# A change to a kernel

A Trainium2 kernel in raw Bass. Each change is traced through the code before it is run; then its result is given, and at the end why.

## The inputs

The reference program's inputs, by name, type and shape:

~~~text
x: float32 [16, 64, 512]
ctx_4096: float32 [16, 64, 512]
pos_BxS2: int32 [16, 64]
mask_BxSxS2_ik0: int32 [16, 64, 64]
L0_attn_w_attn: float32 [512, 1536]
L0_attn_b_attn: float32 [1536]
L0_attn_w_proj: float32 [512, 512]
L0_attn_b_proj: float32 [512]
L0_xattn_Wq: float32 [512, 4096]
L0_xattn_Wk: float32 [512, 1024]
L0_xattn_Wv: float32 [512, 1024]
L0_xattn_Wo: float32 [4096, 512]
L0_ffn_base_W: float32 [512, 512]
L0_ffn_router_W: float32 [8, 512]
L0_ffn_lora_A: float32 [8, 512, 16]
L0_ffn_lora_B: float32 [8, 16, 512]
L1_attn_wq: float32 [4096, 512]
L1_attn_wk: float32 [1024, 512]
L1_attn_wv: float32 [1024, 512]
L1_attn_wo: float32 [512, 4096]
L1_xattn_Wq: float32 [512, 512]
L1_xattn_bq: float32 [512]
L1_xattn_Wk: float32 [512, 512]
L1_xattn_bk: float32 [512]
L1_ffn_gate_q: int32 [1376, 512]
L1_ffn_gate_scale: float32 [1376]
L1_ffn_gate_A: float32 [512, 32]
L1_ffn_gate_B: float32 [32, 1376]
L1_ffn_up_q: int32 [1376, 512]
L1_ffn_up_scale: float32 [1376]
L1_ffn_up_A: float32 [512, 32]
L1_ffn_up_B: float32 [32, 1376]
L1_ffn_down_q: int32 [512, 1376]
L1_ffn_down_scale: float32 [512]
L1_ffn_down_A: float32 [1376, 32]
L1_ffn_down_B: float32 [32, 512]
~~~

## The kernel

This version passes the check below. Parts that the changes do not touch are left out, as marked.

~~~python
import math
from contextlib import ExitStack
import concourse.bass as bass
import numpy as np
from concourse import mybir
F32 = mybir.dt.float32
F32R = mybir.dt.float32r
I32 = mybir.dt.int32
U32 = mybir.dt.uint32
ALU = mybir.AluOpType
ACT = mybir.ActivationFunctionType
AXX = mybir.AxisListType.X
P = 128
B, S, D = 16, 64, 512
TOK = B * S
NT = TOK // P
KC = D // P
HALF = TOK // 2
NH, HD = 32, 128
KVH = 8
GROUP = NH // KVH
NPAIR = KVH // 2
A_HD = D // NH
WINDOW = S + TOK + S
EXPERTS, RANK = 8, 16
INNER, LR_RANK = 1376, 32
NI = -(-INNER // P)
# ... lines 28 to 32 left out
NRAW = 2
def f32(ap):
    return ap.bitcast(F32)
def build_program(nc, io):
    ctx = ExitStack()
    def sb(stack, name, shape, dt=F32):
        return stack.enter_context(nc.sbuf_tensor("sb_" + name, shape, dt))
    def sem(name):
        return ctx.enter_context(nc.semaphore(name))
    xtok = sb(ctx, "xtok", [P, NT, D])
    xT = [sb(ctx, f"xT{i}", [P, KC, TOK], F32R) for i in range(2)]
    ident = sb(ctx, "ident", [P, P])
    zero = sb(ctx, "zero", [P, 1])
    raw = [sb(ctx, f"raw{i}", [P, BLK]) for i in range(NRAW)]
    bankA = [ctx.enter_context(nc.psum_tensor(f"bankA{i}", [P, 512], F32)) for i in range(2)]
    bankT = [ctx.enter_context(nc.psum_tensor(f"bankT{i}", [P, 512], F32)) for i in range(2)]
    bankY = [ctx.enter_context(nc.psum_tensor(f"bankY{i}", [P, 512], F32)) for i in range(2)]
    bankO = ctx.enter_context(nc.psum_tensor("bankO", [P, 2, 512], F32))
# ... lines 51 to 53 left out
        for i, (dst, src) in enumerate(sources):
# ... lines 55 to 59 left out
    def product(out, pairs, start=True, stop=True):
        for i, (lhs, rhs) in enumerate(pairs):
            last = nc.tensor.matmul(out, lhs, rhs, start=start and i == 0, stop=stop and i == len(pairs) - 1)
        return last
    def three(lhs, rhs):
        return [(lhs[0], rhs[0]), (lhs[0], rhs[1]), (lhs[1], rhs[0])]
    def window(kt, b, *lead):
        at = S + b * S - (S if b % 2 == 0 else 0)
        return kt[(*lead, slice(at, at + P))]
# ... lines 69 to 76 left out
    def ln_roots(act, n, g):
        first, end = LN_GROUPS[g]
        act.wait_ge(ln_mean, n * NT + end)
        nc.scalar.activation(rstd[:, first:end], moments[:, first:end, 1], ACT.Sqrt, bias=epsilon[:]).then_inc(ln_sqrt, 1)
# ... lines 81 to 95 left out
    def ln_follow(dve, n, t, early=0):
# ... lines 97 to 109 left out
    def ln_low_parts(dve, n):
        for t in range(NT):
            dve.wait_ge(ln_high, n * NT + t + 1)
            nc.vector.tensor_tensor(xT[1][:, :, t * P:(t + 1) * P], ln_banks[t % 4][:].rearrange("p (k c) -> p k c", k=KC),
                                    f32(xT[0][:, :, t * P:(t + 1) * P]), ALU.subtract).then_inc(ln_low, 1)
    def ln_high_parts(act, n):
        for t in range(NT):
            act.wait_ge(ln_tr, n * NT + t + 1)
            nc.scalar.activation(xT[0][:, :, t * P:(t + 1) * P],
                                 ln_banks[t % 4][:].rearrange("p (k c) -> p k c", k=KC), ACT.Copy).then_inc(ln_high, 1)
    def ln_tensor(pe, n):
        for t in range(NT):
# ... lines 122 to 124 left out
            for k in range(KC):
                done = nc.tensor.transpose(ln_banks[t % 4][:, k * P:(k + 1) * P], xtok[:, t, k * P:(k + 1) * P], ident[:])
            done.then_inc(ln_tr, 1)
    raw_small = [raw[0][:, i * FB:(i + 1) * FB] for i in range(NRAW)]
    def store(sp, n):
        for t in range(NT):
            wait_normalised(sp, n, t)
            sp.dma_start(io["out"][:, t, :], xtok[:, t, :]).then_inc(out_done, 16)
        sp.wait_ge(out_done, NT * 16)
    cmem = ExitStack()
    cT = [sb(cmem, f"cT{i}", [P, KC, TOK], F32R) for i in range(2)]
    def softmax_stages(tag):
        return {k: sem(f"{tag}_{k}") for k in ("masked", "max", "sub", "exp", "sum", "inv", "prob")}
    def in_turns(*steps):
# ... lines 139 to 185 stand in the diff
        blocks += [(io["wp"][:, i * BLK:(i + 1) * BLK], [w[:, i * BLK:(i + 1) * BLK] for w in flat(wbig)]) for i in range(2)]
# ... lines 187 to 194 stand in the diff
                for n, (src, dst) in enumerate(blocks):
                    if n >= KC + NRAW:
                        sp.wait_ge(w_low, n - NRAW + 1)
                    sp.dma_start(ring[n], src).then_inc(v_raw[n] if n < KC else w_raw[n % NRAW], 16)
# ... lines 199 to 208 stand in the diff
            def _(pool):
                nc.gpsimd.memset(zero[:], 0.0).then_inc(zeroed, 1)
                nc.gpsimd.memset(epsilon[:], EPS).then_inc(zeroed, 1)
                pool.wait_ge(zeroed, 2)
                for n, (_, dst) in enumerate(blocks):
                    if n < KC:
                        pool.wait_ge(v_raw[n], 16)
                    else:
                        pool.wait_ge(w_raw[n % NRAW], 16 * ((n - KC) // NRAW + 1))
                    if KC + 2 <= n < 3 * KC:
                        c, a = (n - KC) // 2, (n - KC) % 2
                        pool.wait_ge(a_ready, banks_before(c - 1, 3 + a))
                    high_part(dst[0], ring[n]).then_inc(w_high, 1)
# ... lines 222 to 231 stand in the diff
                pool.wait_ge(clamped, 1)
                pool.wait_ge(a_ready, banks_before(KC, 0))
                for t in range(NT):
                    nc.gpsimd.indirect_dma_start(out=table_rows[:, t, :], out_offset=None, in_=io["rope"],
                                                 in_offset=bass.IndirectOffsetOnAxis(ap=row[:, t:t + 1], axis=0)).then_inc(gathered, 16)
            @block.tensor
            def _(pe):
                for k in range(KC):
                    pe.wait_ge(w_low, k + 1)
                    pe.wait_ge(in_low, k + 1)
                    for t in range(NT):
                        done = product(vbank[t], three([w[:, k, t * P:(t + 1) * P] for w in xT], [w[:, k, :] for w in wbig]), start=k == 0, stop=k == KC - 1)
                        if k == KC - 1:
                            done.then_inc(a_ready, 1)
                def project(c, i, chunks):
                    a, h = i % 2, i // 2
                    if 0 in chunks:
# ... lines 249 to 453 stand in the diff
    def slot_banks(u, final):
        banks = []
        if u + 2 < SLOTS or not final:
            banks.append(("S", u + 2))
        if u in VALUES_AT and not final:
            banks.append(("V", VALUES_AT[u]))
        if u + 6 < SLOTS or not final:
# ... lines 461 to 466 left out
    START = [("V", n) for n in range(4)] + [("K", n) for n in range(4)] + [("Q", n) for n in range(4)] + [("Q", 4), ("S", 0), ("S", 1), ("Q", 5)]
    TURN = [x for u in range(SLOTS) for x in slot_banks(u, False)]
# ... lines 469 to 498 left out
    def grouped_attention(tag, norm, first, source, rope, following):
        w_raw, st, w_high, w_low, padded, a_ready, swapped, roped, turned, qk_done, v_done, \
            t_ready, pt_done, o_ready, o_high, o_low, wo_used, y_ready, y_done = group_sems
        final = first + NPAIR - 1
        with ExitStack() as mem:
# ... lines 504 to 511 left out
            kt = sb(mem, f"{tag}kt", [P, 2, WINDOW])
            V = sb(mem, f"{tag}V", [P, NT, 2 * HD])
            sc = [sb(mem, f"{tag}sc{i}", [P, 2, 2, S]) for i in range(4)]
            pt = [sb(mem, f"{tag}pt{i}", [P, GROUP * S]) for i in range(2)]
            oT = [[sb(mem, f"{tag}oT{i}{p}", [P, GROUP, 2, S], F32R) for p in range(2)] for i in range(2)]
            mx = sb(mem, f"{tag}mx", [P, 2, 4]); sm = sb(mem, f"{tag}sm", [P, 2, 4]); ri = sb(mem, f"{tag}ri", [P, 2, 4])
# ... lines 518 to 526 left out
            dst = {"k": [w[:].rearrange("p h k n -> p (h k n)") for w in wk], "v": [w[:].rearrange("p k n -> p (k n)") for w in wv]}
# ... lines 528 to 535 left out
            with nc.Block() as block:
                @block.sync
                def _(sp):
# ... lines 539 to 542 left out
                    def load(part):
                        for n in range(len(part.blocks)):
                            at = part.weights + n
# ... lines 546 to 548 left out
                            src = io["w_attn"][at] if part.order is not TURN else io["w_attn"][bass.ds(at, 1)].rearrange("a p c -> p (a c)")
# ... lines 550 to 554 left out
                    def split(part):
                        for n, name in enumerate(part.blocks):
                            if part.order is not START:
                                if name == "o0":
                                    pool.wait_ge(wo_used, part.it * 2 + 1)
                                elif name == "o1":
                                    pool.wait_ge(y_done, part.it * SLOTS + 2)
                                elif name == "o2":
                                    pool.wait_ge(wo_used, part.it * 2 + 2)
                                elif name == "o3":
                                    pool.wait_ge(y_done, part.it * SLOTS + NT + 2)
                                else:
                                    used = {"q0": ("Q", 5), "q1": ("Q", 7), "k": ("Q", 5), "v": ("Q", 5), "q2": ("Q", 13), "q3": ("Q", 15)}[name]
                                    pool.wait_ge(a_ready, part.bank(used) + 1)
                            pool.wait_ge(w_raw[n % 2], (part.weights + n - n % 2) * 8 + 16)
                            high_part(dst[name][0], raw[n % 2][:]).then_inc(w_high, 1)
                            pool.wait_ge(w_high, part.weights + n + 1)
                            nc.gpsimd.tensor_tensor(dst[name][1], raw[n % 2][:], f32(dst[name][0]), ALU.subtract).then_inc(w_low, 1)
                            if part.order is START and name == "k":
                                nc.gpsimd.memset(kt[:], 0.0).then_inc(padded, 1)
# ... lines 575 to 608 left out
                            tiles = {"V": 2 * n + 2, "K": NT // 2 * (n % 2 + 1), "Q": NT // 2 * (n // 4 + 1), "S": NT // 2}[kind]
# ... lines 610 to 639 left out
                    def output(part, u):
                        if u % NT == 0:
                            pe.wait_ge(w_low, part.block("o3" if u else "o1"))
                        pe.wait_ge(o_low, part.unit(u) + 2)
                        pe.wait_ge(y_done, part.unit(u) + 1)
                        pairs = [x for h in range(GROUP) for x in three([o[:, h].rearrange("p b q -> p (b q)") for o in oT[u % 2]], [w[:, h, :] for w in wo])]
                        if u % NT == NT - 1:
                            product(bankY[u % 2][:], pairs[:len(pairs) // 2], stop=False).then_inc(wo_used, 1)
                            product(bankY[u % 2][:], pairs[len(pairs) // 2:], start=False).then_inc(y_ready, 1)
                        else:
                            product(bankY[u % 2][:], pairs).then_inc(y_ready, 1)
# ... lines 651 to 705 left out
                    def values(part, n):
                        act.wait_ge(a_ready, part.bank(("V", n)) + 1)
                        i = n % 4 * 2
                        nc.scalar.activation(V[:, i:i + 2, :].rearrange("p t n -> p (t n)"), bankA[part.buffer(("V", n))][:], ACT.Copy).then_inc(v_done, 1)
                    def exp(part, u):
                        act.wait_ge(st["sub"], part.unit(u) + 1)
                        flat = sc[u % 4][:].rearrange("p a b k -> p (a b k)")
                        nc.scalar.activation(flat, flat, ACT.Exp, scale=HD ** -0.5).then_inc(st["exp"], 1)
# ... lines 714 to 779 left out
                    def front(part, u):
                        s3 = sc[u % 4][:].rearrange("p a b k -> p a (b k)")
                        s4 = sc[u % 4][:].rearrange("p a b k -> p (a b) k")
                        dve.wait_ge(a_ready, part.bank(("S", u)) + 1)
                        nc.vector.tensor_tensor(s3, bankA[part.buffer(("S", u))][:].rearrange("p (a c) -> p a c", a=2)[:, :, S:S + P],
                                                bound_of(u).unsqueeze(1).to_broadcast([P, 2, P]), ALU.min).then_inc(st["masked"], 1)
                        yield
                        dve.wait_ge(st["masked"], part.unit(u) + 1)
                        nc.vector.tensor_reduce(mx[:, u % 2, :], s4, AXX, ALU.max).then_inc(st["max"], 1)
                        yield
                        dve.wait_ge(st["max"], part.unit(u) + 1)
                        nc.vector.tensor_tensor(s4, s4, mx[:, u % 2, :].unsqueeze(2).to_broadcast([P, 4, S]), ALU.subtract).then_inc(st["sub"], 1)
                    def back(part, u):
                        s4 = sc[u % 4][:].rearrange("p a b k -> p (a b) k")
                        dve.wait_ge(st["exp"], part.unit(u) + 1)
                        nc.vector.tensor_reduce(sm[:, u % 2, :], s4, AXX, ALU.add).then_inc(st["sum"], 1)
                        yield
                        dve.wait_ge(st["sum"], part.unit(u) + 1)
                        nc.vector.reciprocal(ri[:, u % 2, :], sm[:, u % 2, :]).then_inc(st["inv"], 1)
                        yield
                        dve.wait_ge(st["inv"], part.unit(u) + 1)
                        nc.vector.tensor_tensor(s4, s4, ri[:, u % 2, :].unsqueeze(2).to_broadcast([P, 4, S]), ALU.mult).then_inc(st["prob"], 1)
                    def residual(part, u):
                        t = u % NT
                        dve.wait_ge(y_ready, part.unit(u) + 1)
                        nc.vector.tensor_tensor(xtok[:, t, :], xtok[:, t, :], bankY[u % 2][:], ALU.add).then_inc(y_done, 1)
                        if part.final and u >= NT:
                            dve.wait_ge(y_done, part.unit(u) + 3)
                            ln_follow(dve, norm + 1, t)
# ... lines 809 to 842 left out
        src = raw[n % NRAW][0:rows, 0:cols]
# ... lines 844 to 848 left out
    small = sem("C_small"); a_ready = sem("C_aready"); a_done = sem("C_adone"); route = sem("C_route"); route_exp = sem("C_rexp")
    t_ready = sem("C_tready"); m_high = sem("C_mhigh"); m_low = sem("C_mlow"); y_ready = sem("C_yready"); y_done = sem("C_ydone")
# ... lines 851 to 968 left out
    small = sem("E_small"); a_ready = sem("E_aready"); q_done = sem("E_qdone"); s_ready = sem("E_sready"); st = softmax_stages("E")
    t_ready = sem("E_tready"); p_high = sem("E_phigh"); p_low = sem("E_plow"); y_ready = sem("E_yready"); y_done = sem("E_ydone")
# ... lines 971 to 974 left out
        bias = sb(mem, "Ebias", [P, 2, KC]); same = sb(mem, "Esame", [P, P])
        sc = [sb(mem, f"Esc{i}", [P, 4, P]) for i in range(2)]
        pT = [sb(mem, f"EpT{i}", [P, NT, P], F32R) for i in range(2)]
        mx = sb(mem, "Emx", [P, 2, 4])
# ... lines 979 to 1048 left out
                    nc.vector.tensor_tensor(sc[u][:], bankA[u][:].rearrange("p (t k) -> p t k", t=4), same[:].unsqueeze(1).to_broadcast([P, 4, P]), ALU.min).then_inc(st["masked"], 1)
# ... lines 1050 to 1052 left out
                    nc.vector.tensor_tensor(sc[u][:], sc[u][:], wide(u), ALU.subtract).then_inc(st["sub"], 1)
                for u in range(2):
                    dve.wait_ge(st["exp"], u + 1)
                    nc.vector.tensor_reduce(mx[:, u, :], sc[u][:], AXX, ALU.add).then_inc(st["sum"], 1)
# ... lines 1057 to 1059 left out
                    nc.vector.tensor_tensor(sc[u][:], sc[u][:], wide(u), ALU.mult).then_inc(st["prob"], 1)
# ... lines 1061 to 1072 left out
    small = sem("F_small"); lr_ready = sem("F_lrready"); lr_high = sem("F_lrhigh"); lr_low = sem("F_lrlow")
    gu_ready = sem("F_guready"); scaled = sem("F_scaled"); g_sum = sem("F_gsum"); u_sum = sem("F_usum"); act_done = sem("F_act")
    h_done = sem("F_h"); h_high = sem("F_hhigh"); h_low = sem("F_hlow"); d_ready = sem("F_dready")
    y_ready = sem("F_yready"); y_scaled = sem("F_yscaled"); y_sum = sem("F_ysum"); y_done = sem("F_ydone")
    NU = NI * 2
    with ExitStack() as mem:
# ... lines 1079 to 1084 left out
        stack = [sb(mem, f"Fstack{i}", [3 * LR_RANK, TOK], F32R) for i in range(2)]
# ... lines 1086 to 1088 left out
        scale = sb(mem, "Fscale", [P, 2, NI]); dscale = sb(mem, "Fdscale", [P, D])
# ... lines 1090 to 1104 left out
        with nc.Block() as block:
# ... lines 1106 to 1131 left out
            def _(pe):
# ... lines 1133 to 1153 left out
                for last in (False, True):
# ... lines 1155 to 1158 left out
                    for h in range(2):
                        cols = slice(h * HALF, (h + 1) * HALF)
                        done = product(bankA[h][0:LR_RANK, :], [x for i in ([NI - 1] if last else range(NI - 1)) for x in three([w[:, i, :] for w in a_d], [s[:, i, cols] for s in hT])],
# ... lines 1162 to 1205 left out
            def _(dve):
# ... lines 1207 to 1216 left out
                for n in range(NU):
# ... lines 1218 to 1224 left out
                    nc.vector.tensor_tensor(us[h][:], us[h][:], gs[h], ALU.mult).then_inc(h_done, 1)
                    dve.wait_ge(h_high, n + 1)
                    cols = slice(h * HALF, (h + 1) * HALF)
                    nc.vector.tensor_tensor(hT[1][:, i, cols], us[h][:], f32(hT[0][:, i, cols]), ALU.subtract).then_inc(h_low, 1)
                for h in range(2):
                    cols = slice(h * HALF, (h + 1) * HALF)
                    dve.wait_ge(lr_high, 8 + 2 * h + 2)
                    nc.vector.scalar_tensor_tensor(stack[0][R1, cols], bankA[h][R0, :], LR, f32(stack[0][R0, cols]), ALU.mult, ALU.subtract).then_inc(lr_low, 1)
                for t in range(NT):
                    dve.wait_ge(y_ready, t + 1)
                    nc.vector.tensor_tensor(gs[t % 2], bankY[t % 2][:], dscale[:], ALU.mult).then_inc(y_scaled, 1)
                    dve.wait_ge(y_scaled, t + 1)
                    nc.vector.tensor_tensor(gs[t % 2], gs[t % 2], bankT[t % 2][:], ALU.add).then_inc(y_sum, 1)
                    dve.wait_ge(y_sum, t + 1)
                    nc.vector.tensor_tensor(xtok[:, t, :], xtok[:, t, :], gs[t % 2], ALU.add).then_inc(y_done, 1)
                    dve.wait_ge(y_done, t + 1)
                    ln_follow(dve, 5, t)
    ctx.close()
def layouts(i):
    def feat(w):
        return w.reshape(-1, P, w.shape[1]).transpose(1, 0, 2)
    a = {}
    a["x_tok"] = i["x"].reshape(NT, P, D).transpose(1, 0, 2)
    a["xT"] = feat(i["x"].reshape(TOK, D).T)
    a["ctxT"] = feat(i["ctx_4096"].reshape(TOK, D).T)
    a["ident"] = np.eye(P, dtype=np.float32)
    w, b = i["L0_attn_w_attn"], i["L0_attn_b_attn"]
    kq = np.stack([feat(w[:, D:2 * D]), feat(w[:, 0:D])], 1).reshape(P, 2, KC, KC, P)
    a["wqk"] = kq.transpose(3, 1, 0, 2, 4).reshape(KC, 2, P, D)
# ... lines 1254 to 1269 stand in the diff
        v = wv.reshape(KC, P, NPAIR, 2 * HD).transpose(1, 2, 0, 3)
        pair = lambda w, n: [w[:, n:n + 2], w[:, n + 2:n + 4]]
        blocks = [v[:, 0], k[:, 0:2]] + pair(q, 0)
        for it in range(NPAIR):
            h = 2 * it * GROUP
            blocks += pair(o, h) + pair(q, h + GROUP)
            if it + 1 < NPAIR:
                blocks += [k[:, 2 * it + 2:2 * it + 4], v[:, it + 1]]
# ... lines 1278 to 1280 left out
        return np.stack([x.reshape(P, BLK) for x in blocks])
    a["w_attn"] = np.concatenate([attention_blocks(*(i["L0_xattn_W" + c] for c in "qkvo")),
                                  attention_blocks(*(i["L1_attn_w" + c].T for c in "qkvo"))])
    a["pos"] = i["pos_BxS2"].reshape(NT, P).T
    m = i["mask_BxSxS2_ik0"].transpose(1, 0, 2)
    a["mask"] = np.concatenate([m, m]).reshape(P, NT, P)
    inv = (1.0 / np.float32(10000.0) ** (np.arange(0, HD, 2, dtype=np.float32) / HD)).astype(np.float32)
# ... lines 1288 to 1316 left out
def kernel(**inputs):
# ... lines 1318 to 1321 left out
    io = {k: nc.dram_tensor("in_" + k, v.shape, mybir.dt.from_np(v.dtype), kind="ExternalInput").ap() for k, v in arrays.items()}
    io["out"] = nc.dram_tensor("out_dram", (P, NT, D), F32, kind="ExternalOutput").ap()
# ... lines 1324 to 1326 left out
~~~

## The check

Each version is built for the chip and then run in the instruction-level simulator with its race detector on. The run must end, and the outputs must be finite and agree with the reference within bounds. A version can fail by a data race, a semaphore race, a deadlock, NaN or inf, wrong values, a read of memory that it has not written, or a refusal by the build. The simulator fills memory that was never written with NaN and refuses most reads of bytes that still belong to an earlier tile.

## Change 1, to the kernel above

~~~diff
--- before.py
+++ after.py
@@ -139,47 +139,44 @@
         steps = [s for s in steps if s]
         while steps:
             steps = [s for s in steps if next(s, steps) is not steps]
-    QUADS = B // 4
-    PER_CHUNK = QUADS * 4
-    UNITS = KC * PER_CHUNK
+    UNITS = KC * NT
     HEADS = NH // KC
-    OUTPUT_AT = UNITS - PER_CHUNK + 6
-    AHEAD = 3
+    LAST_CHUNK = UNITS - NT
+    AHEAD = 2
     v_raw = [sem(f"A_vraw{k}") for k in range(KC)]; w_raw = raw_of["A"]
-    w_high = sem("A_whigh"); w_low = sem("A_wlow"); zeroed = sem("A_zeroed")
+    w_high = sem("A_whigh"); w_low = sem("A_wlow"); zeroed = sem("A_zeroed"); v_zero = sem("A_vzero")
     in_xT = [sem(f"A_inxT{k}") for k in range(KC)]; in_high = sem("A_inhigh"); in_low = sem("A_inlow"); in_tok = sem("A_intok")
     clamped = sem("A_clamped"); gathered = sem("A_gathered"); small = sem("A_small"); pbias = sem("A_pbias")
-    a_ready = sem("A_aready"); v_done = sem("A_vdone"); q_done = sem("A_qdone"); k_done = sem("A_kdone"); m_done = sem("A_mdone")
+    a_ready = sem("A_aready"); v_even = sem("A_veven"); v_odd = sem("A_vodd")
+    k_moved = sem("A_kmoved"); k_done = sem("A_kdone"); q_done = sem("A_qdone")
     s_ready = sem("A_sready"); st = softmax_stages("A")
-    t_ready = sem("A_tready"); pt_done = sem("A_ptdone"); o_ready = sem("A_oready")
-    o_even = sem("A_oeven"); o_odd = sem("A_oodd"); o_high = sem("A_ohigh"); o_low = sem("A_olow")
+    t_ready = sem("A_tready"); pt_done = sem("A_ptdone"); o_ready = sem("A_oready"); o_done = sem("A_odone")
+    e_high = sem("A_ehigh"); e_low = sem("A_elow"); o_high = sem("A_ohigh"); o_low = sem("A_olow")
     y_ready = sem("A_yready"); y_done = sem("A_ydone")
     with ExitStack() as mem:
         with ExitStack() as early:
             table_rows = sb(early, "table_rows", [P, NT, 2 * P])
         wqk = [sb(mem, f"Awqk{i}", [P, 2, KC, P], F32R) for i in range(2)]
         wbig = [sb(mem, f"Awbig{i}", [P, KC, D], F32R) for i in range(2)]
-        V = sb(mem, "AV", [P, NT, D])
-        q = sb(mem, "Aq", [P, TOK])
-        qm = [sb(mem, f"Aqm{i}", [P, 4, HEADS, S]) for i in range(2)]
-        kt = [sb(mem, f"Akt{i}", [P, WINDOW]) for i in range(2)]
+        V = sb(mem, "AV", [P, KC, B, P])
         with ExitStack() as early:
             rawx = sb(early, "rawx", [P, KC, TOK])
             rawv = sb(early, "rawv", [P, KC, D])
-        oT = [sb(mem, f"AoT{i}", [P, KC, TOK], F32R) for i in range(2)]
+        kd = [sb(mem, f"Akd{h}", [P, NT, 4, S]) for h in range(2)]
+        oS = [[sb(mem, f"AoS{i}{p}", [P, KC, P], F32R) for p in range(2)] for i in range(2)]
+        qz = [sb(mem, f"Aqz{h}", [P, KC, 4, S]) for h in range(2)]
+        kt = sb(mem, "Akt", [P, KC, 2, S])
+        first_o = sb(mem, "AfirstO", [P, NT, P])
         ring = [rawv[:, k, :] for k in range(KC)]
-        alibi = sb(mem, "Aalibi", [P, NH // 2, P])
-        bqk = sb(mem, "Abqk", [P, 2, KC]); bp = sb(mem, "Abp", [P, D])
+        alibi = sb(mem, "Aalibi", [P, KC, D])
+        bqk = sb(mem, "Abqk", [P, 2, KC]); bv = sb(mem, "Abv", [P, KC]); bp = sb(mem, "Abp", [P, D])
         pos = sb(mem, "Apos", [P, NT], I32); row = sb(mem, "Arow", [P, NT], U32)
-        parity = sb(mem, "Aparity", [P, 2])
-        own = sb(mem, "Aown", [P, HEADS])
-        with ExitStack() as early:
-            bv = sb(early, "Abv", [P, D])
-        sc = [sb(mem, f"Asc{i}", [P, 2, 2, S]) for i in range(3)]
-        pt = [sb(mem, f"Apt{i}", [P, 2, P]) for i in range(2)]
-        mx = sb(mem, "Amx", [P, 2, 4]); sm = sb(mem, "Asm", [P, 2, 4]); ri = sb(mem, "Ari", [P, 2, 4])
-        oc = sb(mem, "Aoc", [P, 2, 2, S]); od = sb(mem, "Aod", [P, 2, 2, S])
+        own = sb(mem, "Aown", [P, 4])
+        sc = [sb(mem, f"Asc{i}", [P, HEADS, S]) for i in range(3)]
+        pt = [sb(mem, f"Apt{i}", [P, D]) for i in range(2)]
+        mx = sb(mem, "Amx", [P, 2, HEADS]); sm = sb(mem, "Asm", [P, 2, HEADS]); ri = sb(mem, "Ari", [P, 2, HEADS])
         vbank = [bankY[0][:], bankY[1][:], bankA[0][:], bankA[1][:], bankT[0][:], bankT[1][:], bankO[:, 0, :], bankO[:, 1, :]]
+        LOW, HIGH = slice(0, S), slice(S, P)
         flat = lambda ws: [w[:].rearrange("p k n -> p (k n)") for w in ws]
         blocks = [(io["wv"][:, k * D:(k + 1) * D], [w[:, k, :] for w in wbig]) for k in range(KC)]
         blocks += [(io["wqk"][c, a], [w[:, a].rearrange("p k n -> p (k n)") for w in wqk]) for c in range(KC) for a in range(2)]
@@ -187,8 +184,11 @@
         blocks += [(io["ctxT"][:, k, :], [c[:, k, :] for c in cT]) for k in range(KC)]
         ring += [raw[(n - KC) % NRAW][:, 0:blocks[n][0].shape[1]] for n in range(KC, len(blocks))]
         banks_before = lambda c, i: NT + 4 * c + i
+        v_blocks = lambda rows, j: V[rows].rearrange("p c b (m j d) -> p (c b m) j d", j=2, d=A_HD)[:, :, j, :]
         def slot(n):
-            return n // PER_CHUNK, n // 4 % QUADS, n % 4
+            return n // NT, n % NT // KC, n % KC
+        def v_drained(engine, t):
+            engine.wait_ge(v_odd if t % 2 else v_even, 4 * (t // 2 + 1))
         with nc.Block() as block:
             @block.sync
             def _(sp):
@@ -199,10 +199,9 @@
                     if n < KC:
                         sp.dma_start(rawx[:, n, :], io["xT"][:, n, :]).then_inc(in_xT[n], 16)
                     if n == KC:
-                        for dst, name in ((pos, "pos"), (bqk, "bqk"), (parity, "parity"), (own, "own"), (alibi, "alibi"), (ident, "ident")):
+                        for dst, name in ((bqk, "bqk"), (bv, "bv"), (own, "own"), (alibi, "alibi"), (ident, "ident"), (pos, "pos")):
                             sp.dma_start(dst[:], io[name]).then_inc(small, 16)
-                        for dst, name in ((bv, "bv"), (bp, "bp")):
-                            sp.dma_start(dst[:], io[name].to_broadcast([P, D])).then_inc(small, 16)
+                        sp.dma_start(bp[:], io["bp"].to_broadcast([P, D])).then_inc(small, 16)
                         sp.dma_start(xtok[:], io["x_tok"]).then_inc(in_tok, 16)
                 load_ahead(sp, w_low, len(blocks), raw_of["G"], group_sources(0))
             @block.gpsimd
@@ -222,10 +221,15 @@
                     pool.wait_ge(w_high, n + 1)
                     nc.gpsimd.tensor_tensor(dst[1], ring[n], f32(dst[0]), ALU.subtract).then_inc(w_low, 1)
                     if n == KC - 1:
-                        for k in kt:
-                            nc.gpsimd.memset(k[:], 0.0).then_inc(zeroed, 1)
+                        for z in qz:
+                            nc.gpsimd.memset(z[:], 0.0).then_inc(zeroed, 1)
+                    if n == KC + 1:
+                        pool.wait_ge(zeroed, 4)
+                        pool.wait_ge(w_low, n + 1)
+                        nc.gpsimd.memset(v_blocks(HIGH, 0), 0.0).then_inc(v_zero, 1)
+                        pool.wait_ge(v_zero, 2)
                     if n == KC + 3:
-                        pool.wait_ge(small, 128)
+                        pool.wait_ge(small, 112)
                         pool.wait_ge(in_tok, 16)
                         for t in range(NT):
                             nc.gpsimd.tensor_tensor(xtok[:, t, :], xtok[:, t, :], bp[:], ALU.add).then_inc(pbias, 1)
@@ -249,205 +253,228 @@
                         if h == 0:
                             pe.wait_ge(w_low, KC + 2 * c + a + 1)
                         if c == 0 and h == 0:
-                            pe.wait_ge(v_done, a + 1)
+                            v_drained(pe, a)
+                        elif a == 0:
+                            pe.wait_ge(k_moved, 3 * (2 * c + h))
                         else:
-                            pe.wait_ge((k_done, q_done)[a], 2 * c + h)
+                            pe.wait_ge(q_done, 3 * (2 * c + h))
                     cols = slice(h * HALF, (h + 1) * HALF)
                     done = product(bankY[a][:], [x for k in chunks for x in three([w[:, a, k, :] for w in wqk], [w[:, k, cols] for w in xT])],
                                    start=0 in chunks, stop=KC - 1 in chunks)
                     if KC - 1 in chunks:
                         done.then_inc(a_ready, 1)
                 def scores(n):
-                    c, quad, m = slot(n)
+                    c, h, pr = slot(n)
+                    if n < 2:
+                        v_drained(pe, 2 + n)
+                    else:
+                        pe.wait_ge(st["masked"], n - 1)
+                    if pr == 0:
+                        pe.wait_ge(k_done, 4 * (2 * c + h + 1))
+                        pe.wait_ge(q_done, 3 * (2 * c + h + 1))
+                    for a in range(2):
+                        done = nc.tensor.matmul(bankA[n % 2][:, a * 256:(a + 1) * 256], qz[h][:, pr, 2 * a:2 * a + 2, :].rearrange("p f s -> p (f s)"),
+                                                kd[h][:, 2 * pr + a].rearrange("p j k -> p (j k)"), start=True, stop=True)
+                    done.then_inc(s_ready, 1)
+                def attend(n):
+                    c, bp_ = n // NT, n % NT
                     if n == 0:
-                        pe.wait_ge(v_done, 4)
-                    if n % PER_CHUNK == 0:
-                        pe.wait_ge(k_done, 2 * (c + 1))
-                    if m == 0:
-                        pe.wait_ge(m_done, HEADS * (n // 4 + 1))
+                        pe.wait_ge(v_zero, 2)
+                        v_drained(pe, NT - 2)
+                        v_drained(pe, NT - 1)
                     if n >= 2:
-                        pe.wait_ge(st["masked"], n - 1)
-                    for j in range(4):
-                        done = nc.tensor.matmul(bankA[n % 2][:, j * P:(j + 1) * P], qm[quad % 2][:, j, 2 * m:2 * m + 2, :].rearrange("p e q -> p (e q)"),
-                                                window(kt[c % 2], quad * 4 + j, slice(None)), start=True, stop=True)
-                    done.then_inc(s_ready, 1)
-                def output(t, half):
-                    if t == 0 and half == 0:
+                        pe.wait_ge(o_done, n - 1)
+                    pe.wait_ge(pt_done, n + 1)
+                    for a in range(2):
+                        for e in range(2):
+                            for jj in range(2):
+                                b, m = 2 * bp_ + e, jj + (0 if a == e else 2)
+                                at = (2 * a + jj) * P + e * S
+                                done = nc.tensor.matmul(bankO[32 * m:32 * m + 32, n % 2, e * S:(e + 1) * S], V[:, c, b, 32 * m:32 * m + 32],
+                                                        pt[n % 2][:, at:at + S], start=True, stop=True)
+                    done.then_inc(o_ready, 1)
+                def output_early(t):
+                    if t == 0:
                         pe.wait_ge(w_low, 3 * KC + 2)
-                        pe.wait_ge(k_done, 2 * KC)
-                        pe.wait_ge(q_done, 2 * KC)
-                    if half == 0:
-                        pe.wait_ge(o_low, 3 * QUADS + t // 2 + 1)
-                        if t >= 2:
-                            pe.wait_ge(y_done, t - 1)
-                    done = product(bankY[t % 2][:], [x for k in (2 * half, 2 * half + 1) for x in three([w[:, k, t * P:(t + 1) * P] for w in oT], [w[:, k, :] for w in wbig])],
-                                   start=half == 0, stop=half == 1)
-                    if half:
-                        done.then_inc(y_ready, 1)
+                    if t < 2:
+                        pe.wait_ge((k_moved, q_done)[t], 6 * KC)
+                    else:
+                        pe.wait_ge(y_done, t - 1)
+                    pe.wait_ge(e_low, 2 * (t + 1))
+                    product(bankY[t % 2][:], [x for k in range(KC - 1) for x in three([w[:, k, :] for w in oS[t % 2]], [w[:, k, :] for w in wbig])], stop=False)
+                def output_last(t):
+                    pe.wait_ge(o_low, t + 1)
+                    product(bankY[t % 2][:], three([w[:, KC - 1, :] for w in oS[t % 2]], [w[:, KC - 1, :] for w in wbig]), start=False).then_inc(y_ready, 1)
                 for i in range(4):
                     project(0, i, range(KC))
+                pe.wait_ge(small, 112)
                 for n in range(AHEAD):
                     scores(n)
-                pe.wait_ge(small, 128)
-                pe.wait_ge(v_done, NT)
                 for n in range(UNITS):
-                    c, quad, m = slot(n)
                     pe.wait_ge(st["prob"], n + 1)
                     if n >= 2:
                         pe.wait_ge(pt_done, n - 1)
-                    for j in range(2):
-                        done = nc.tensor.transpose(bankT[n % 2][:, j * P:(j + 1) * P], sc[n % 3][:, j].rearrange("p b k -> p (b k)"), ident[:])
+                    else:
+                        v_drained(pe, 4 + n)
+                    for i in range(4):
+                        done = nc.tensor.transpose(bankT[n % 2][:, i * P:(i + 1) * P], sc[n % 3][:, 2 * i:2 * i + 2, :].rearrange("p j k -> p (j k)"), ident[:])
                     done.then_inc(t_ready, 1)
                     if n + AHEAD < UNITS:
                         scores(n + AHEAD)
-                    if c + 1 < KC:
-                        project(c + 1, n // 4 % 4, [n % 4])
-                    if n >= OUTPUT_AT:
-                        output((n - OUTPUT_AT) // 2, n % 2)
-                    pe.wait_ge(pt_done, n + 1)
-                    if m == 0 and n:
-                        pe.wait_ge(o_even, n // 2)
-                        pe.wait_ge(o_odd, n // 2)
-                    for j in range(4):
-                        b, par, bpair = quad * 4 + j, j % 2, j // 2
-                        rows = slice(S * par, S * par + S)
-                        done = nc.tensor.matmul(bankO[32 * m:32 * m + 32, par, bpair * P:(bpair + 1) * P],
-                                                V[rows, b // 2, c * P + 32 * m:c * P + 32 * m + 32], pt[n % 2][rows, bpair, :], start=True, stop=True)
-                    done.then_inc(o_ready, 1)
-                for t in range((UNITS - OUTPUT_AT) // 2, NT):
-                    output(t, 0)
-                    output(t, 1)
+                    if n < LAST_CHUNK:
+                        project(n // NT + 1, n % NT // 2, (range(0, 2), range(2, 4))[n % 2])
+                    else:
+                        output_early(n - LAST_CHUNK)
+                        if n > LAST_CHUNK:
+                            output_last(n - LAST_CHUNK - 1)
+                    attend(n)
+                output_last(NT - 1)
             @block.scalar
             def _(act):
                 for k in range(KC):
                     act.wait_ge(in_xT[k], 16)
                     nc.scalar.activation(xT[0][:, k, :], rawx[:, k, :], ACT.Copy).then_inc(in_high, 1)
-                def drain(c, i):
-                    h, half = i // 2, slice(i // 2 * HALF, (i // 2 + 1) * HALF)
-                    act.wait_ge(a_ready, banks_before(c, i) + 1)
-                    if i % 2 == 0:
-                        if c >= 2:
-                            act.wait_ge(s_ready, PER_CHUNK * (c - 1))
-                        nc.scalar.activation(kt[c % 2][:, S + half.start:S + half.stop], bankY[0][:], ACT.Identity, bias=bqk[:, 1, c:c + 1]).then_inc(k_done, 1)
-                    else:
-                        if c:
-                            act.wait_ge(m_done, HEADS * (4 * c - 2 + 2 * h))
-                        nc.scalar.activation(q[:, half], bankY[1][:], ACT.Identity, bias=bqk[:, 0, c:c + 1]).then_inc(q_done, 1)
-                def by_head(step):
-                    g, part = step // 4, step % 4
-                    if part == 0:
-                        act.wait_ge(q_done, g // 2 + 1)
-                        if g >= 2:
-                            act.wait_ge(s_ready, 4 * (g - 1))
-                    for e in (2 * part, 2 * part + 1):
-                        nc.scalar.activation(qm[g % 2][:, :, e, :], q[:, g % QUADS * 256:(g % QUADS + 1) * 256].rearrange("p (b s) -> p b s", s=S),
-                                             ACT.Copy, scale=own[:, e:e + 1]).then_inc(m_done, 1)
+                def values(t):
+                    act.wait_ge(a_ready, t + 1)
+                    for e in range(2):
+                        for j, rows in enumerate((LOW, HIGH)):
+                            nc.scalar.activation(V[rows, :, 2 * t + e, :].rearrange("p c (m j d) -> p c m j d", j=2, d=A_HD)[:, :, :, j, :],
+                                                 vbank[t][e * S:(e + 1) * S].rearrange("p (c m j d) -> p c m j d", c=KC, j=2, d=A_HD)[:, :, :, j, :],
+                                                 ACT.Copy).then_inc(v_odd, 1)
+                def keys(c, h):
+                    act.wait_ge(a_ready, banks_before(c, 2 * h) + 1)
+                    if c or h:
+                        act.wait_ge(k_done, 4 * (2 * c + h))
+                    src = bankY[0][:].rearrange("p (r e s) -> p r e s", e=2, s=S)
+                    nc.scalar.activation(kt[LOW], src[LOW], ACT.Identity, bias=bqk[LOW, 1, c:c + 1]).then_inc(k_moved, 1)
+                    for e in range(2):
+                        nc.scalar.activation(kt[HIGH, :, e, :], src[HIGH, :, 1 - e, :], ACT.Identity, bias=bqk[HIGH, 1, c:c + 1]).then_inc(k_moved, 1)
+                    act.wait_ge(k_moved, 3 * (2 * c + h + 1))
+                    if c:
+                        act.wait_ge(s_ready, NT * (c - 1) + KC * (h + 1))
+                    for j in range(4):
+                        nc.scalar.activation(kd[h][:, :, j, :], kt[:].rearrange("p r e s -> p (r e) s"), ACT.Copy, scale=own[:, j:j + 1]).then_inc(k_done, 1)
+                def queries(c, h):
+                    act.wait_ge(a_ready, banks_before(c, 2 * h + 1) + 1)
+                    if c:
+                        act.wait_ge(s_ready, NT * (c - 1) + KC * (h + 1))
+                    src = bankY[1][:].rearrange("p (r e s) -> p r e s", e=2, s=S)
+                    nc.scalar.activation(qz[h][LOW, :, 0:4:3, :], src[LOW], ACT.Identity, bias=bqk[LOW, 0, c:c + 1]).then_inc(q_done, 1)
+                    for e in range(2):
+                        nc.scalar.activation(qz[h][HIGH, :, 2 - e, :], src[HIGH, :, e, :], ACT.Identity, bias=bqk[HIGH, 0, c:c + 1]).then_inc(q_done, 1)
                 def exp(n):
                     act.wait_ge(st["sub"], n + 1)
-                    tile = sc[n % 3][:].rearrange("p a b k -> p (a b k)")
+                    tile = sc[n % 3][:].rearrange("p j k -> p (j k)")
                     nc.scalar.activation(tile, tile, ACT.Exp).then_inc(st["exp"], 1)
-                def split(g):
-                    c, quad = g // QUADS, g % QUADS
-                    act.wait_ge(o_odd, 2 * (g + 1))
-                    nc.scalar.activation(oT[0][:, c, quad * 256:(quad + 1) * 256], od[:].rearrange("p a b k -> p (a b k)"), ACT.Copy).then_inc(o_high, 1)
-                act.wait_ge(small, 128)
+                def move(n):
+                    c, t = n // NT, n % NT
+                    act.wait_ge(o_ready, n + 1)
+                    src = bankO[:, n % 2, 0:P]
+                    if n < LAST_CHUNK:
+                        nc.scalar.activation(V[:, c - 1, t, :] if c else first_o[:, t, :], src, ACT.Identity, bias=bv[:, c:c + 1]).then_inc(o_done, 1)
+                    else:
+                        if t >= 2:
+                            act.wait_ge(y_ready, t - 1)
+                        nc.scalar.activation(oS[t % 2][0][:, c, :], src, ACT.Identity, bias=bv[:, c:c + 1]).then_inc(o_high, 1)
+                def split_early(t):
+                    if t >= 2:
+                        act.wait_ge(y_ready, t - 1)
+                    act.wait_ge(o_done, LAST_CHUNK - NT + t + 1)
+                    nc.scalar.activation(oS[t % 2][0][:, 0, :], first_o[:, t, :], ACT.Copy).then_inc(e_high, 1)
+                    nc.scalar.activation(oS[t % 2][0][:, 1:KC - 1, :], V[:, 0:KC - 2, t, :], ACT.Copy).then_inc(e_high, 1)
+                act.wait_ge(small, 112)
+                for t in range(1, NT, 2):
+                    values(t)
                 act.wait_ge(zeroed, 4)
-                for i in range(4):
-                    drain(0, i)
-                    if i == 1:
-                        for step in range(4):
-                            by_head(step)
-                for step in range(4, 7):
-                    by_head(step)
+                for h in range(2):
+                    keys(0, h)
+                    queries(0, h)
                 exp(0)
                 exp(1)
                 for n in range(UNITS):
                     act.wait_ge(t_ready, n + 1)
                     if n >= 2:
                         act.wait_ge(o_ready, n - 1)
-                    nc.scalar.activation(pt[n % 2][:].rearrange("p a b -> p (a b)"), bankT[n % 2][:, 0:256], ACT.Copy).then_inc(pt_done, 1)
-                    if n % 4 == 0 and n:
-                        if n <= UNITS - PER_CHUNK:
-                            drain((n + 12) // PER_CHUNK, (n // 4 - 1) % 4)
-                        split(n // 4 - 1)
-                    if n + 2 < UNITS:
-                        exp(n + 2)
-                    if n + 7 < UNITS:
-                        by_head(n + 7)
-                split(UNITS // 4 - 1)
+                    nc.scalar.activation(pt[n % 2][:], bankT[n % 2][:], ACT.Copy).then_inc(pt_done, 1)
+                    if n:
+                        move(n - 1)
+                    if n + AHEAD < UNITS:
+                        exp(n + AHEAD)
+                    if n % 2 == 0 and 2 <= n <= LAST_CHUNK:
+                        c, i = (n - 2) // NT + 1, (n - 2) % NT // 2
+                        (queries if i % 2 else keys)(c, i // 2)
+                    if n >= LAST_CHUNK - 1 and n - LAST_CHUNK + 1 < NT:
+                        split_early(n - LAST_CHUNK + 1)
+                move(UNITS - 1)
                 ln_roots(act, 0, 0)
                 ln_rest(act, 0)
             @block.vector
             def _(dve):
+                nc.vector.memset(v_blocks(LOW, 1), 0.0).then_inc(v_zero, 1)
                 for k in range(KC):
                     dve.wait_ge(in_high, k + 1)
                     nc.vector.tensor_tensor(xT[1][:, k, :], rawx[:, k, :], f32(xT[0][:, k, :]), ALU.subtract).then_inc(in_low, 1)
                 def values(t):
                     dve.wait_ge(a_ready, t + 1)
-                    nc.vector.tensor_tensor(V[:, t, :], vbank[t], bv[:], ALU.add).then_inc(v_done, 1)
+                    for e in range(2):
+                        for j, rows in enumerate((LOW, HIGH)):
+                            nc.vector.tensor_copy(V[rows, :, 2 * t + e, :].rearrange("p c (m j d) -> p c m j d", j=2, d=A_HD)[:, :, :, j, :],
+                                                  vbank[t][e * S:(e + 1) * S].rearrange("p (c m j d) -> p c m j d", c=KC, j=2, d=A_HD)[:, :, :, j, :]).then_inc(v_even, 1)
                 def front(n):
-                    c, quad, m = slot(n)
-                    s4 = sc[n % 3][:].rearrange("p a b k -> p (a b) k")
+                    s3 = sc[n % 3][:]
                     dve.wait_ge(s_ready, n + 1)
                     if n >= 3:
                         dve.wait_ge(t_ready, n - 2)
-                    nc.vector.scalar_tensor_tensor(sc[n % 3][:].rearrange("p a b k -> p a (b k)"), bankA[n % 2][:].rearrange("p (a c) -> p a c", a=2)[:, :, S:S + P], 1.0 / A_HD,
-                                                   alibi[:, c * 4 + m, :].unsqueeze(1).to_broadcast([P, 2, P]), ALU.mult, ALU.add).then_inc(st["masked"], 1)
+                    nc.vector.scalar_tensor_tensor(s3.rearrange("p j k -> p (j k)"), bankA[n % 2][:], 1.0 / A_HD, alibi[:, n // NT, :], ALU.mult, ALU.add).then_inc(st["masked"], 1)
                     yield
                     dve.wait_ge(st["masked"], n + 1)
-                    nc.vector.tensor_reduce(mx[:, n % 2, :], s4, AXX, ALU.max).then_inc(st["max"], 1)
+                    nc.vector.tensor_reduce(mx[:, n % 2, :], s3, AXX, ALU.max).then_inc(st["max"], 1)
                     yield
                     dve.wait_ge(st["max"], n + 1)
-                    nc.vector.tensor_tensor(s4, s4, mx[:, n % 2, :].unsqueeze(2).to_broadcast([P, 4, S]), ALU.subtract).then_inc(st["sub"], 1)
+                    nc.vector.tensor_tensor(s3, s3, mx[:, n % 2, :].unsqueeze(2).to_broadcast([P, HEADS, S]), ALU.subtract).then_inc(st["sub"], 1)
                 def back(n):
-                    s4 = sc[n % 3][:].rearrange("p a b k -> p (a b) k")
+                    s3 = sc[n % 3][:]
                     dve.wait_ge(st["exp"], n + 1)
-                    nc.vector.tensor_reduce(sm[:, n % 2, :], s4, AXX, ALU.add).then_inc(st["sum"], 1)
+                    nc.vector.tensor_reduce(sm[:, n % 2, :], s3, AXX, ALU.add).then_inc(st["sum"], 1)
                     yield
                     dve.wait_ge(st["sum"], n + 1)
                     nc.vector.reciprocal(ri[:, n % 2, :], sm[:, n % 2, :]).then_inc(st["inv"], 1)
                     yield
                     dve.wait_ge(st["inv"], n + 1)
-                    nc.vector.tensor_tensor(s4, s4, ri[:, n % 2, :].unsqueeze(2).to_broadcast([P, 4, S]), ALU.mult).then_inc(st["prob"], 1)
-                def gather(g):
-                    dve.wait_ge(o_ready, 4 * g + 4)
-                    for par in range(2):
-                        nc.vector.tensor_scalar(oc[:, :, par, :], bankO[:, par, 0:256].rearrange("p (a c) -> p a c", a=2)[:, :, 0:S],
-                                                parity[:, 0:1], None, ALU.mult).then_inc(o_even, 1)
-                    yield
-                    dve.wait_ge(o_even, 2 * g + 2)
-                    if g:
-                        dve.wait_ge(o_low, g)
-                    for par in range(2):
-                        nc.vector.scalar_tensor_tensor(od[:, :, par, :], bankO[:, par, 0:256].rearrange("p (a c) -> p a c", a=2)[:, :, S:P],
-                                                       parity[:, 1:2], oc[:, :, par, :], ALU.mult, ALU.add).then_inc(o_odd, 1)
-                def low(g):
-                    c, cols = g // QUADS, slice(g % QUADS * 256, (g % QUADS + 1) * 256)
-                    dve.wait_ge(o_high, g + 1)
-                    nc.vector.tensor_tensor(oT[1][:, c, cols], od[:].rearrange("p a b k -> p (a b k)"), f32(oT[0][:, c, cols]), ALU.subtract).then_inc(o_low, 1)
+                    nc.vector.tensor_tensor(s3, s3, ri[:, n % 2, :].unsqueeze(2).to_broadcast([P, HEADS, S]), ALU.mult).then_inc(st["prob"], 1)
+                def low_early(t):
+                    dve.wait_ge(e_high, 2 * (t + 1))
+                    if t >= 2:
+                        dve.wait_ge(y_ready, t - 1)
+                    nc.vector.tensor_tensor(oS[t % 2][1][:, 0, :], first_o[:, t, :], f32(oS[t % 2][0][:, 0, :]), ALU.subtract).then_inc(e_low, 1)
+                    nc.vector.tensor_tensor(oS[t % 2][1][:, 1:KC - 1, :], V[:, 0:KC - 2, t, :], f32(oS[t % 2][0][:, 1:KC - 1, :]), ALU.subtract).then_inc(e_low, 1)
+                def low_last(t):
+                    dve.wait_ge(o_high, t + 1)
+                    nc.vector.scalar_tensor_tensor(oS[t % 2][1][:, KC - 1, :], bankO[:, t % 2, 0:P], bv[:, KC - 1:KC], f32(oS[t % 2][0][:, KC - 1, :]),
+                                                   ALU.add, ALU.subtract).then_inc(o_low, 1)
+                    dve.wait_ge(o_low, t + 1)
                 def residual(t):
                     dve.wait_ge(y_ready, t + 1)
                     dve.wait_ge(pbias, t + 1)
                     nc.vector.tensor_tensor(xtok[:, t, :], xtok[:, t, :], bankY[t % 2][:], ALU.add).then_inc(y_done, 1)
                     dve.wait_ge(y_done, t + 1)
                     ln_follow(dve, 0, t)
-                dve.wait_ge(small, 128)
+                dve.wait_ge(small, 112)
                 nc.vector.tensor_scalar(row[:], pos[:], 0, ROPE_ROWS - 1, ALU.max, ALU.min).then_inc(clamped, 1)
-                for t in range(NT):
+                for t in range(0, NT, 2):
                     values(t)
-                dve.wait_ge(v_done, NT)
                 in_turns(front(0))
                 in_turns(front(1), back(0))
                 for n in range(UNITS):
-                    in_turns(gather(n // 4 - 1) if n % 4 == 0 and n else None, front(n + 2) if n + 2 < UNITS else None, back(n + 1) if n + 1 < UNITS else None)
-                    if n % 4 == 1 and n > 4:
-                        low(n // 4 - 1)
-                    if n > OUTPUT_AT and n % 2:
-                        residual((n - OUTPUT_AT) // 2)
-                in_turns(gather(UNITS // 4 - 1))
-                low(UNITS // 4 - 1)
-                for t in range((UNITS - OUTPUT_AT) // 2, NT):
-                    residual(t)
+                    if n > LAST_CHUNK:
+                        low_last(n - LAST_CHUNK - 1)
+                    in_turns(front(n + AHEAD) if n + AHEAD < UNITS else None, back(n + 1) if n + 1 < UNITS else None)
+                    if n >= LAST_CHUNK - 1 and n - LAST_CHUNK + 1 < NT:
+                        low_early(n - LAST_CHUNK + 1)
+                    if n > LAST_CHUNK:
+                        residual(n - LAST_CHUNK - 1)
+                low_last(NT - 1)
+                residual(NT - 1)
     SLOTS = 2 * NT
     KEYS_AT = SLOTS - 3
     VALUES_AT = {10: 4, 12: 5, 14: 6, 15: 7}
@@ -1254,16 +1281,16 @@
     a["wv"] = feat(w[:, 2 * D:]).reshape(P, KC * D)
     a["wp"] = feat(i["L0_attn_w_proj"]).reshape(P, KC * D)
     a["bqk"] = b[:2 * D].reshape(2, KC, P).transpose(2, 0, 1)
-    a["bv"] = b[2 * D:].reshape(1, D)
+    a["bv"] = b[2 * D:].reshape(KC, P).T
     a["bp"] = i["L0_attn_b_proj"].reshape(1, D)
     base = 2 ** (-2 ** (-(math.log2(NH) - 3)))
     slopes = (base ** np.arange(1, NH + 1, dtype=np.float32)).astype(np.float32)
     rel = (np.arange(S)[None, :] - np.arange(S)[:, None])
     bias = np.where(rel[None] <= 0, slopes[:, None, None] * rel[None].astype(np.float32), np.float32(OFF)).astype(np.float32)
-    a["alibi"] = np.concatenate([bias, bias], 2).reshape(NH // 2, 2 * S, 2 * S).transpose(1, 0, 2)
-    even = (np.arange(P) % 32 < 16).astype(np.float32)
-    a["parity"] = np.stack([even, 1 - even], 1)
-    a["own"] = np.repeat(np.eye(P // A_HD, dtype=np.float32), A_HD, 0)
+    local = np.arange(4)[None, None] + 4 * (np.arange(2)[:, None, None] != np.arange(2)[None, :, None])
+    heads = 8 * np.arange(KC)[None, :, None, None] + local[:, None]
+    a["alibi"] = bias[heads].transpose(0, 4, 1, 2, 3, 5).reshape(P, KC, D)
+    a["own"] = np.tile(np.repeat(np.eye(4, dtype=np.float32), A_HD, 0), (2, 1))
     def attention_blocks(wq, wk, wv, wo):
         heads = lambda w: w.reshape(KC, P, -1, HD).transpose(1, 2, 0, 3)
         q, k, o = heads(wq), heads(wk), wo.reshape(NH, HD, D).transpose(1, 0, 2)
~~~

### Trace

1. The hunks in order.
 - Constants: `UNITS = KC * NT` = 32, `LAST_CHUNK` = 24, `AHEAD` = 2.
 - Semaphores: new `v_zero`, `v_even`/`v_odd`, `k_moved`, `o_done`, `e_high`/`e_low`; `v_done`, `m_done`, `o_even`, `o_odd` go.
 - SBUF: V becomes [P,4,16,128]; new `kd`, `oS`, `qz`, `kt`, `first_o`; `sc` and `pt` widen.
 - sync: seven small DMAs.
 - gpsimd: memsets of `qz` and of half of V; wait on `small` 112.
 - tensor, scalar, vector: new scores, `attend`, `output_early`/`output_last`, `values`, `keys`, `queries`, `move`, `split_early`, `low_early`, `low_last`.
 - Host: `bv`, `alibi` and `own` re-laid.

2. Space and overlays. Is anything laid over live bytes? `rawx` is 16384 B and `rawv` 8192 B. `kd` takes 2 x 8192 = 16384 and `oS` 4 x 2048 = 8192, so these two fill the freed region exactly and `qz` starts past it. The early memset of `qz` therefore misses the landing input. `kd` is first written in `keys(0,0)` after `a_ready` 9, which PE raises only after `in_low` 4, so `rawx` has been read. `oS` is written near the end. `table_rows` (8 KiB) lies under `wqk`, and its gather waits `a_ready` 24, after all projections. V grows 16 KiB while `oT`, `q` and `qm` shrink by more. Closed.

3. Small inputs. Six DMAs plus `bp` make 7 x 16 = 112, which every wait names in full. `own` is [P,4], `alibi` reshapes to [P,4,512], `bv` is [P,4]; the destinations match.

4. V contents. `values` writes LOW with j=0 and HIGH with j=1; the memsets write `v_blocks(LOW, 1)` on VectorE and `v_blocks(HIGH, 0)` on GpSimd. Together these are all bytes, disjointly. Do the waits cover them? `attend(0)` waits `v_zero` 2 and `v_drained` 6 and 7, which means `v_even` 16 and `v_odd` 16; four tiles of four increments on each engine give 16. `v_zero` has two incrementing engines, but both waits ask for the total. Closed.

5. Score layout. Unit n has c, h, pr. `qz` LOW puts e=0 in f=0 and e=1 in f=3; HIGH puts e=0 in f=2 and e=1 in f=1. `kt` HIGH is swapped by `1 - e`. For a=0, f=0 pairs low heads of e=0 with low keys of e=0, and f=1 pairs high heads of e=1 with swapped keys of e=1. a=1 mirrors this. Host `local` adds 4 where e differs from a, the same map. In `attend`, `m = jj + (0 if a == e else 2)` picks the matching head pair, and the output lands at partitions 32m. The values agree.

6. Reuse of score buffers. `keys(c,h)` waits `s_ready` 8(c-1)+4(h+1): for c=1, h=0 that is 4, and `scores(3)` is issued in PE trip 1, while ACT runs `keys(1,0)` at n=2. `scores(8)`, issued in PE trip 6, asks `k_done` 12 and `q_done` 9; ACT gives these at n=2 and n=4. Bank drains: `scores` 0 and 1 wait `v_drained` 2 and 3, the transposes 4 and 5, the projections 0 and 1. The PSUM page of the Trainium skill asks for a guard by bank and quadrant; these waits supply it.

7. Storing outputs in V. `move(n)` with c of 1 or 2 writes `V[:, c - 1, t, :]`. Is that chunk still being read? Its last reader is the `attend` of unit 8c-1, and `o_ready` n+1 with n at least 8c lies past it; PE matmuls complete in program order by the TensorE page of the Trainium skill. Closed.

8. Reuse of bankO. `attend(n)` has `if n >= 2: pe.wait_ge(o_done, n - 1)`. Who raises `o_done`? Only `move`, in the branch `if n < LAST_CHUNK`. Moves 0 to 23 give 24 increments. The other branch ends in `.then_inc(o_high, 1)`, `low_last` ends in `o_low`, and `split_early` only waits on `o_done`, at 17 to 24. The name is new in this block, and its every use stands in the diff.
 - n=2: asks 1, given by `move(0)`.
 - n=13: asks 12, given by `move(11)`.
 - n=25: asks 24, given by `move(23)`, the last increment.
 - n=26: asks 25, which never comes.

9. Does the run reach trip 26? In trip 24, `output_early(0)` needs `k_moved` 24 (8 calls x 3) and `e_low` 2, from `low_early(0)` at VectorE n=23. Trip 25: `output_early(1)` needs `e_low` 4; `output_last(0)` needs `o_low` 1 from `low_last(0)`, which needs `move(24)`, which ACT makes at n=25 after `t_ready` 26. `attend(25)` passes with 24. Trip 26: `output_early(2)` needs `y_done` 1 (residual 0, VectorE n=25) and `e_low` 6; `output_last(1)` needs `o_low` 2, from `move(25)`. All arrive. `attend(26)` then stands on `o_done` 25.

10. What stops behind it? PE never issues `attend(26)`, so `o_ready` stays at 26. ACT's `move(26)` at n=27 needs 27, and before that `t_ready` 28 needs PE. VectorE's `low_last(2)` needs `o_high` 3. No increment of `o_done` lies behind any of these waits, so no schedule frees PE.

11. Other end-of-block places. `oS[t % 2]` reuse waits `y_ready` t-1 on ACT and VectorE. The reads of bankO by ACT and VectorE in the last chunk are ordered by `o_high`, and the next write of that bank would follow `output_last`'s wait on `o_low`. No race shows there.

12. Weighing. Layouts, overlays and drains close. The wait in `attend` outgrows its semaphore at unit 26: 25 wanted, 24 the lifetime total, on every schedule. The forecast is a hang in the first attention block, before any output is compared.

Verdict before the run: it deadlocks (chance of passing: 3 in 100).

### Result

The version deadlocked.

~~~text
DeadlockException: Deadlock detected!
simulate(): machine quiescent with 6 timeline(s) still parked — deadlock:
  The program has branches, so an instruction said to be still to come may never run.
  Core 0: PE is stuck at I-1114 (EventSemaphore, just before kernel.py:293): A_odone (Sem157) is 24 and must be >= 25. Everything found on this core that adds to it has run; ACT I-1616 (Activation, kernel.py:374) is the last in program order.
  Core 0: DVE is stuck at I-2156 (TensorScalarPtr, kernel.py:453): A_ohigh (Sem160) is 2 and must be >= 3. ACT I-1654 (Activation, kernel.py:378) would add 1, but comes 3 instructions after I-1650, where ACT is stuck; 5 more instructions would add to it.
  Core 0: PL is stuck at I-2304 (EventSemaphore, just before kernel.py:59): barrier_Pool_Activation_PE_DVE_SP_gather (Sem96) is 1 and must be >= 4. SP I-6001 (Drain, just before kernel.py:896) would add 1, but comes 39 instructions after I-2302, where SP is stuck; 22 more instructions would add to it.
  Core 0: SP is stuck at I-2302 (EventSemaphore, just before kernel.py:567): barrier_Pool_Activation_PE_DVE_SP_release (Sem97) is 0 and must be >= 1. PL I-2305 (EventSemaphore, just before kernel.py:59) would add 4, but comes 1 instruction after I-2304, where PL is stuck; 5 more instructions would add to it.
  Core 0: ACT is stuck at I-1650 (EventSemaphore, just before kernel.py:398): A_tready (Sem154) is 27 and must be >= 28. PE I-1128 (Matmult, kernel.py:320) would add 1, but comes 13 instructions after I-1114, where PE is stuck; 4 more instructions would add to it.
~~~

## Trying a fix

Step 8 found this fault. PE's line of the message is its arithmetic: `A_odone` stays at 24 and `attend(26)` asks 25. The waits on `A_ohigh` and `A_tready` are step 10's followers. From unit 26 the guard must name `o_low`, raised by `low_last`, the bank's final reader after `move`.

~~~diff
--- before.py
+++ after.py
@@ -283,5 +283,7 @@
                         v_drained(pe, NT - 2)
                         v_drained(pe, NT - 1)
-                    if n >= 2:
+                    if n >= LAST_CHUNK + 2:
+                        pe.wait_ge(o_low, n - LAST_CHUNK - 1)
+                    elif n >= 2:
                         pe.wait_ge(o_done, n - 1)
                     pe.wait_ge(pt_done, n + 1)
~~~

Units 26 to 31 ask `o_low` 1 to 6, and `output_last` in the same trip has already asked 2 to 7, so no new blocking arises. `low_last` waits for `o_high`, so both readers of bankO are covered. Units 2 to 25 keep `o_done` 1 to 24. The main risk is hidden: residuals 0 to 6 now run before the last `move`, and a wait inside the left-out part of `ln_follow` could block there. Values were never compared either. Chance of passing: 80 in 100.

The patched version deadlocked.

~~~text
DeadlockException: Deadlock detected!
simulate(): machine quiescent with 14 timeline(s) still parked — deadlock:
  Core 0: ACT waits for PE, PE waits for DVE, DVE waits for ACT.
  The program has branches, so an instruction said to be still to come may never run.
  Core 0: ACT is stuck at I-1702 (EventSemaphore, just before kernel.py:380): A_oready (Sem156) is 31 and must be >= 32. PE I-1286 (Matmult, kernel.py:295) would add 1, but comes 11 instructions after I-1274, where PE is stuck.
  Core 0: PE is stuck at I-1274 (Matmult, kernel.py:62): A_olow (Sem161) is 6 and must be >= 7. DVE I-2261 (TensorScalarPtr, kernel.py:455) would add 1, but comes 2 instructions after I-2257, where DVE is stuck; 1 more instruction would add to it.
  Core 0: DVE is stuck at I-2257 (Reciprocal, kernel.py:104): ln_sqrt (Sem112) is 0 and must be >= 1. A
~~~

### A second try, on top of the first

The first fault is gone: `attend(30)` passed, and a second one that it hid now shows. The message is cut after DVE's line, but its head gives the ring. ACT stands in `move(31)`, asking `A_oready` 32 from `attend(31)`. PE stands before it in `output_last(6)`, asking `A_olow` 7. DVE owes that from `low_last(6)`, the start of its trip 31, but is held earlier, likely in `ln_follow` of `residual(5)`, on `ln_sqrt` 1. Only `ln_roots(act, 0, 0)` gives this, and change 1 put `move(UNITS - 1)` in front of it while moving residuals 5 and 6 into the loop. A repair must take the first roots before the last `move`. Moving the `ln_roots` line alone keeps the loop's order and the residuals' overlap.

~~~diff
--- before.py
+++ after.py
@@ -408,6 +408,6 @@
                     if n >= LAST_CHUNK - 1 and n - LAST_CHUNK + 1 < NT:
                         split_early(n - LAST_CHUNK + 1)
+                ln_roots(act, 0, 0)
                 move(UNITS - 1)
-                ln_roots(act, 0, 0)
                 ln_rest(act, 0)
             @block.vector
~~~

The first roots need only `ln_mean` of their group, which DVE likely raises before its wait on `ln_sqrt`. Then `low_last(6)` runs on `o_high` 7 from `move(30)`, PE reaches `attend(31)`, and `move(31)` asks `y_ready` 6, already given. `ln_rest` stays behind it. The remaining risks are the left-out bound of the first group, should it need a later residual, and the values, not yet compared. No space or count changes, so passing is likely. Chance of passing: 86 in 100.

The patched version passed the check.

The run confirms both repairs in the simulator; the patched version was not run on a chip. Neither hunk is enough alone: with the first the run still deadlocked, and without it `attend(26)` still asks 25 of `o_done`. The first try's "residuals 0 to 6 now run before the last `move`" is wrong for residual 6: it follows `low_last(6)`, and nothing that `move(31)` needs waits for it. "the guard must name `o_low`" is too strong: `output_last` already asks for more in the same trip, so the wait adds no order. "A repair must take the first roots before the last `move`" is too: `low_last(6)` before `residual(5)` frees PE. "Only `ln_roots(act, 0, 0)`" rests on left-out lines. The place of DVE's stop follows from the message: line 104 lies inside `ln_follow`, and `low_last(6)` comes 2 instructions later, so the call is that of `residual(5)`.

## Why change 1 failed

A wait above a semaphore's lifetime total never passes; that comes from the code. A chip would hang too, as the hang page of the Trainium skill says of unsatisfiable semaphore waits. Before the change, `gather` raised `o_even` and `o_odd` for every group to the end, so the guard of bankO never outgrew them.

The second fault has another rule: an in-order engine must not wait for a result while it still owes something that the result's producer waits for first. Before the change, the last `gather` and `low` stood before residuals 5 to 7, so VectorE then owed nothing that ScalarE needed to reach `ln_roots`. With the loop's new order, `low_last(6)` and `low_last(7)` stand behind `residual(5)`.

The trace in hindsight. Step 8 decided the first fault: it listed every increment of `o_done` and found the first unit that asks for more. Steps 9 and 10 hold: trip 26 is reached, and nothing behind the stop can free it. One detail is false: step 1 says that GpSimd clears half of V, but `v_blocks(HIGH, 0)` is half of the partitions and half of each row there, a quarter of V. Step 4 has the coverage right, and the verdict does not rest on step 1.

The trace stopped at the first hang and missed the second. Step 11 looked at the end of the block for races only, and no step followed `ln_follow` and `ln_roots` over the last trips, though the diff shows residuals 5 and 6 moving into the loop. The patched version keeps the layouts and overlays of steps 2 to 7 and passes, so no fault showed there in the simulator.

To carry over. When a change splits a drain into two branches that raise different semaphores, total each one's increments over the whole loop and compare the total with the largest value any wait asks of it, at the first and last trips after the split. Then carry on past the first hang: where work moves into a loop, trace the last trips of every engine for a ring of waits.
